# A change to a kernel

A Trainium2 kernel in raw Bass. Each change is traced through the code before it is run; then its result is given, and at the end why.

## The inputs

From the reference program:

~~~python
kernel_name = 'mk_decoder_preln_d2_seqx_r8_4de48b'
~~~

The reference program's inputs, by name, type and shape:

~~~text
x: float32 [64, 64, 256]
ctx_512: float32 [64, 64, 64]
L0_attn_norm_scale: float32 [256]
L0_attn_in_proj_w: float32 [256, 1284]
L0_attn_conv_weight: float32 [4, 512]
L0_attn_conv_bias: float32 [512]
L0_attn_A_log: float32 [4]
L0_attn_dt_bias: float32 [4]
L0_attn_D: float32 [512]
L0_attn_out_proj_w: float32 [512, 256]
L0_xattn_Wq: float32 [2048, 256]
L0_xattn_w_kc_q: float32 [16, 128, 192]
L0_xattn_w_kc_kv: float32 [16, 128, 64]
L0_xattn_W_qr: float32 [16, 192, 64]
L0_xattn_W_kr: float32 [16, 64, 64]
L0_xattn_Wo: float32 [256, 2048]
L0_ffn_Wr: float32 [256, 7]
L0_ffn_br: float32 [7]
L0_ffn_gate_bias: float32 [7]
L0_ffn_Wup: float32 [7, 256, 256]
L0_ffn_bup: float32 [7, 256]
L0_ffn_Wgate: float32 [7, 256, 256]
L0_ffn_bgate: float32 [7, 256]
L0_ffn_Wdown: float32 [7, 256, 256]
L0_ffn_bdown: float32 [7, 256]
L0_ffn_Wsu: float32 [256, 256]
L0_ffn_bsu: float32 [256]
L0_ffn_Wsg: float32 [256, 256]
L0_ffn_bsg: float32 [256]
L0_ffn_Wsd: float32 [256, 256]
L0_ffn_bsd: float32 [256]
L1_attn_time_decay: float32 [256]
L1_attn_time_first: float32 [256]
L1_attn_time_mix_key: float32 [1, 1, 256]
L1_attn_time_mix_value: float32 [1, 1, 256]
L1_attn_time_mix_receptance: float32 [1, 1, 256]
L1_attn_Wk: float32 [256, 256]
L1_attn_Wv: float32 [256, 256]
L1_attn_Wr: float32 [256, 256]
L1_attn_Wo: float32 [256, 256]
L1_ffn_gate_w: float32 [64, 256]
L1_ffn_mask_up_w: float32 [8, 256, 8]
L1_ffn_gate_proj_w: float32 [8, 176, 256]
L1_ffn_up_proj_w: float32 [8, 176, 256]
L1_ffn_down_proj_w: float32 [8, 256, 176]
L1_ffn_inv_map: int32 [8, 8]
~~~

## The kernel

This version passes the check below. Parts that the changes do not touch are left out, as marked.

~~~python
from contextlib import ExitStack
import numpy as np
import concourse.bass as bass
from concourse import mybir
ALU = mybir.AluOpType
ACT = mybir.ActivationFunctionType
F32 = mybir.dt.float32
U32 = mybir.dt.uint32
NJ = 70
I32 = mybir.dt.int32
AX = mybir.AxisListType.X
P = 128
NT = 32
TB = 2
NB = 4
NBLK = NT // TB
NTH = 4
LATER = 16
ON_ACT = (False, False)
BEHIND = (1, 2, 1, 2)
ARENA = 5680
SMALL = 400
LANE_BANKS = [(0, 1), (2, 3), (4, 5), (6, 7)]
NH = 16
NEG = -1.0e38
class Call:
    def __init__(self, select, args, kwargs):
        self.select, self.args, self.kwargs = select, args, kwargs
    def on(self, eng):
        return self.select(eng)(*self.args, **self.kwargs)
class Made(Call):
    def __init__(self, fn, ns):
        self.fn, self.ns, self.args = fn, ns, (None, None, None)
    def on(self, eng):
        return self.ns if isinstance(eng, Lengths) else self.fn(eng)
def op(select, *args, **kwargs):
    return Call(select, args, kwargs)
def width(ap):
    n = 1
    for d in ap.shape[1:]:
        n *= d
    return n
def volume(ap):
    return ap.shape[0] * width(ap)
def pointers(args):
    return sum(not isinstance(a, (int, float)) and a is not None and len(a.shape) == 2 and a.shape[1] == 1
               for a in args)
class Lengths:
    def matmul(self, out, lhsT, rhs, **_):
        return max(4 * width(rhs) / 2.4, 214) * (0.5 if lhsT.shape[0] == 32 else 1)
    def transpose(self, out, in_, ident):
        return width(out) / 1.2
    def activation(self, out, in_, func, bias=0.0, scale=1.0, **_):
        return 70 + width(out) / 1.2 + 93 * pointers([bias, scale])
    def tensor_scalar(self, out, in0, scalar1, scalar2, *_):
        return 65 + width(out) / 0.96 / (2 if "SB" in str(in0.space) else 1) + 65 * min(1, pointers([scalar1, scalar2]))
    def scalar_tensor_tensor(self, out, in0, scalar, *_):
        return 65 + width(out) / 0.96 + 65 * pointers([scalar])
    def flat(self, out, *_):
        return 68 + width(out) / 0.96
    def reciprocal(self, out, in_):
        return 68 + 6.25 * width(out)
    def reduce(self, out, in_, *_):
        return 68 + width(in_) / 0.96
    def match_replace(self, out, *_):
        return 136 + width(out) / 0.96
    def scan(self, out, *_):
        return 68 + width(out) / 0.96
    def dma_start(self, out, in_):
        return 60
# ... lines 71 to 74 left out
    def tensor_tensor(self, out, in0, in1, how):
        return 150 + width(out) * (2.1 if how != ALU.pow else 250)
    def tensor_scalar(self, out, *_):
        return 150 + width(out) * 1.5
    def memset(self, out, _):
        return 40 + width(out) * 0.85
    def indirect_dma_start(self, *_):
        return 1000
TABLES = {ACT.Exp: 1, ACT.Silu: 2, ACT.Ln: 3}
TABLE_NS = 1283
SWITCH_NS = 1283
LAG = {"pe": 197, "act": 150, "dve": 128, "pool": 90, "sp": 2500}
PE_LAG = 125
class Ins:
    def __init__(self, queue, call, after, lane, job):
        self.queue, self.call, self.after, self.lane, self.job = queue, call, after, lane, job
        self.sem, self.step, self.value, self.end, self.used = None, 1, 0, None, False
class Queue:
    def __init__(self, name, sem, lengths):
        self.name, self.sem, self.lengths = name, sem, lengths
        self.lanes, self.pending, self.lane, self.job = {}, {}, -1, 0
        self.order = []
    def wait(self, *tokens):
        self.pending.setdefault(self.lane, []).extend(x for x in tokens if x is not None)
    def put(self, call, *tokens):
        self.wait(*tokens)
        ins = Ins(self, call, self.pending.pop(self.lane, []), self.lane, self.job)
        ins.sem = self.sem
        self.lanes.setdefault(self.lane, []).append(ins)
        return ins
    def dma(self, call, sem, *tokens):
        ins = self.put(call, *tokens)
        ins.sem, ins.step, ins.used = sem, 16, True
        return ins
    @property
    def last(self):
        lane = self.lanes.get(self.lane)
        return lane[-1] if lane else None
# ... lines 113 to 125 left out
class ArrayClock:
    WINDOW = 4096 / 1.2
    def __init__(self):
        self.at, self.busy, self.cold = 0, 0.0, True
# ... lines 130 to 142 left out
def order(queues):
    clock = {q: 0.0 for q in queues}
    heads = {(q, lane): 0 for q in queues for lane in q.lanes}
    ready = {}
# ... lines 147 to 150 left out
    def other(ins):
        t = TABLES.get(ins.call.args[2], 0) if ins.queue.name == "act" else 0
        return t if t != table[0] else 0
    left = sum(len(v) for q in queues for v in q.lanes.values())
    while left:
        best = None
        for (q, lane), n in heads.items():
            ins = q.lanes[lane][n] if n < len(q.lanes[lane]) else None
            if ins is None:
                continue
            at = ready.get(ins)
            if at is None:
                at = 0.0
                for dep in ins.after:
                    if dep.end is None:
                        at = None
                        break
                    at = max(at, dep.end + (LAG["sp"] if dep.step == 16 else LAG[dep.queue.name]) + (PE_LAG if q.name == "pe" else 0))
                if at is None:
                    continue
                ready[ins] = at
            key = (max(at, clock[q]) + (SWITCH_NS if other(ins) else 0), ins.job)
            if best is None or key < best[0]:
                best = (key, q, lane, ins)
        assert best is not None, "the lanes wait for each other"
        (start, _), q, lane, ins = best
        heads[(q, lane)] += 1
        length = ins.call.on(q.lengths)
        if other(ins):
            table[0] = other(ins)
            start += TABLE_NS - SWITCH_NS
        clock[q] = clk.run(start, length) if q.name == "pe" else start + length
        ins.end = clock[q]
        if q.name == "sp":
            moving = max(moving, clock[q]) + 4 * volume(ins.call.args[0]) / 330
            ins.end = moving
        q.order.append(ins)
        left -= 1
    for q in queues:
        for ins in q.order:
            for dep in ins.after:
                dep.used = True
    for q in queues:
        for ins in q.order:
            if ins.used:
                counts[id(ins.sem)] = counts.get(id(ins.sem), 0) + ins.step
                ins.value = counts[id(ins.sem)]
    return max(clock.values())
CONSTS = {"ident": 128, "tri": 128, "gt": 128, "cos": 64, "sin": 64, "mv": 64, "mk": 8, "mg": 8, "eid": 1,
          "lt": 128, "one": 128, "jj": 70}
PARAMS = {
    "w_in": 2 * 1284, "nscale": 2, "convw": 16, "convb": 4, "dskip": 4, "alog": 4, "dtb": 4, "w_out": 4 * 256,
    "rb": 7, "gb": 7, "mix": 6, "tdf": 4, "w_kvro": 8 * 256,
}
def build(nc, t, out):
    ctx = ExitStack()
    with ctx:
        def sb(name, n, parts=P, dt=F32):
            return ctx.enter_context(nc.sbuf_tensor(name, [parts, n], dt))
        sems = {}
        def sem(name):
            if name not in sems:
                sems[name] = ctx.enter_context(nc.semaphore(name))
            return sems[name]
        SB = {n: sb("c_" + n, w) for n, w in {**CONSTS, **PARAMS}.items() if n not in ("w_in", "w_out")}
        EARLY = sb("EARLY", 2568 + 1024 + 2048 + 2048)
        SB["w_in"], SB["w_out"] = EARLY[:, 0:2568], EARLY[:, 2568:3592]
        X = sb("X", NT * 256)[:, :].rearrange("p (t c) -> p t c", t=NT)
        Aw = EARLY[:, 3592:5640].rearrange("p (k n) -> p k n", k=2)
        Bw = EARLY[:, 5640:7688].rearrange("p (h n) -> p h n", h=8)
        BIG = sb("BIG", 12448)
        acst = sb("acst", 64)
        mhalf = sb("mhalf", 8)
        td65 = sb("td65", 2 * NB * 65)
        zrow = sb("zrow", 256)
        om = sb("om", 6)
        invt = sb("invt", 64, 64, I32)
        MS = sb("MS", 224)[:, :].rearrange("p (e t) -> p e t", e=7)
        PR = sb("PR", 256)[:, :].rearrange("p (e t) -> p e t", e=8)
# ... lines 230 to 232 left out
        hd = nc.dram_tensor("rows_by_token", (NT * P, 256), F32).ap()
        hs_d = nc.dram_tensor("rows_by_slot", (NJ * P, 256), F32).ap()
        ys_d = nc.dram_tensor("results_by_slot", (NJ * P, 256), F32).ap()
# ... lines 236 to 238 left out
        banks = [ctx.enter_context(nc.psum_tensor(f"ps{i}", [P, 512], F32)) for i in range(8)]
        def program():
            T = Queue("pe", sem("s_pe"), Lengths())
            V = Queue("dve", sem("s_dve"), Lengths())
            A = Queue("act", sem("s_act"), Lengths())
            G = Queue("pool", sem("s_pool"), PoolLengths())
            S = Queue("sp", sem("s_sp"), Lengths())
            queues = (T, V, A, G, S)
            ident = SB["ident"][:, :]
            loads = {}
            def load(name, dst, src, wait=()):
                s = sem("l_" + name)
                S.wait(*wait)
                loads[name] = S.dma(op(lambda e: e.dma_start, dst, src), s)
            xsem = []
            def turn_of(job, lane="loads"):
                S.lane, S.job = (lane, job) if job else (-1, 0)
            def load_x(n):
                xsem.append(S.dma(op(lambda e: e.dma_start, X[:, 4 * n:4 * n + 4, :],
                    t["x"][512 * n:512 * n + 512, :].rearrange("(t p) c -> p t c", p=P)),
                      sem(f"l_x{n}")))
# ... lines 260 to 268 left out
            ROUTED = BIG[:, 0:10752].rearrange("p (a e n) -> p a e n", a=3, e=7)
            SHARED = BIG[:, 10752:12288]
            UP, UG, UD = (SHARED[:, 512 * n:512 * n + 512].rearrange("p (k n) -> p k n", k=2) for n in range(3))
            moe_b = BIG[:, 12288:12320].rearrange("p (a e k) -> p a e k", a=2, e=8)
            moe_r = BIG[:, 12320:12334].rearrange("p (k n) -> p k n", k=2)
            WG = BIG[:, 0:5632].rearrange("p (k n) -> p k n", k=2)
            WD = BIG[:, 5632:8448].rearrange("p (k n) -> p k n", k=11)
            MG = BIG[0:64, 8448:11264]
            MW = BIG[:, 11264:11392].rearrange("p (k n) -> p k n", k=2)
            GW = BIG[:, 11392:11520].rearrange("p (k n) -> p k n", k=2)
            PM = BIG[0:64, 11520:11584]
# ... lines 280 to 287 left out
            def mm(out_ap, lhsT, rhs, start, stop):
                return op(lambda e: e.matmul, out_ap, lhsT, rhs, start=start, stop=stop, skip_group_check=True)
# ... lines 290 to 300 left out
            class Thread:
                def __init__(self, i):
                    self.i, self.done, self.at = i, [], 0
                    self.banks = LANE_BANKS[i]
                    self.arena = arenas[i]
                    self.free = {b: None for b in self.banks}
                    self.csem = sem(f"s_ctx{i}")
                    self.esem = (sem(f"s_ea{i}"), sem(f"s_eb{i}"))
                    self.rsem, self.wsem, self.gsem = sem(f"s_rd{i}"), sem(f"s_wr{i}"), sem(f"s_sw{i}")
                def bank(self):
                    b = self.banks[self.at % len(self.banks)]
                    self.at += 1
                    T.wait(self.free[b])
                    return b, banks[b]
                def start(self, blk=None, rank=0):
                    jobs[0] += 1
                    for q in queues:
                        q.lane, q.job = self.i, jobs[0]
                    self.ao = self.so = 0
                    for q in (V, G, S, A):
                        q.wait(*self.done)
                    if blk is not None:
                        for q in (V, G):
                            q.wait(*xdone.get(blk, ()))
                def cut(self, n, parts=P):
                    self.ao += n
                    assert self.ao <= ARENA, self.ao
                    return self.arena[0:parts, self.ao - n:self.ao]
                def sm(self, n):
                    self.so += n
                    assert self.so <= SMALL, self.so
                    return stores[self.i][:, self.so - n:self.so]
                def end(self, blk=None):
                    self.done = [q.last for q in (T, V, A, G)]
                    if blk is not None:
                        xdone[blk] = list(self.done)
                    for q in queues:
                        q.lane, q.job = -1, 0
            xdone = {}
            threads = [Thread(i) for i in range(NTH)]
            def norm(th, blk, hview, rms=None, on_act=False):
# ... lines 342 to 373 left out
                return a
            def turned(th, h, ready, dst):
                b, ps = th.bank()
                T.wait(loads["ident"])
                for k in range(2):
                    for i in range(TB):
                        tok = T.put(op(lambda e: e.transpose, ps[:, k * 256 + i * P:k * 256 + i * P + P],
                    h[:, i, k * P:k * P + P], ident), ready)
                th.free[b] = c = A.put(op(lambda e: e.activation, dst, ps[:, :].rearrange("p (k n) -> p k n", k=2)
                    if len(dst.shape) == 3 else
                    ps[:, :].rearrange("p (k b s) -> p k b s", k=2, b=NB),
                    ACT.Copy), tok)
                return c
            def stage1(th, blk):
# ... lines 388 to 394 left out
                BC = th.cut(512).rearrange("p (f n) -> p f n", f=2)
# ... lines 396 to 453 left out
                th.free[b] = bc_ok = A.put(op(lambda e: e.activation,
                    BC[:, :, :], ps[:, :].rearrange("p (f n) -> p f n", f=2), ACT.Copy), tok)
                T.wait(loads["tri"])
                for i in range(TB):
                    ts = slice(i * P, i * P + P)
                    xt = (hl, h)[i].rearrange("p t (a n) -> p (t a) n", a=2)
                    Gh = (hT.rearrange("p k n -> p (k n)"), g2nd)[i].rearrange("p (f n) -> p f n", f=4)
                    E = cv[:, 2 * i:2 * i + 2, :].rearrange("p a (b n) -> p (a b) n", b=2)
# ... lines 462 to 467 left out
                    xt[:, :, :], ps[:, :].rearrange("p (f n) -> p f n", f=4), ACT.Copy), tok)
                    G.wait(dt_ok, loads["gt"], bc_mm)
                    for f in range(4):
                        gh = G.put(op(lambda e: e.tensor_scalar, Gh[:, f, :], SB["gt"][:, :],
# ... lines 472 to 474 left out
                    th.free[b] = cm = V.put(op(lambda e: e.tensor_tensor, cbm, ps2[:, 0:P], SB["tri"][:, :], ALU.mult),
                                            cb, loads["tri"])
# ... lines 477 to 500 left out
            def products(th, hf):
# ... lines 502 to 511 left out
                L = {}
# ... lines 513 to 550 left out
            def ctx_rows(th, blk, dst):
                for e2 in range(2):
                    ct = S.dma(op(lambda e: e.dma_start, dst[64 * e2:64 * e2 + 64, :, :],
                                  t["ctx"][NB * blk:NB * blk + NB, :, :].rearrange("b l d -> l b d")), th.csem)
                return ct
            def row_softmax(th, src, dst, mxs, sms, groups, tok, scale=1.0, n=64):
                v = V.put(op(lambda e: e.tensor_reduce, mxs, src, AX, ALU.max), tok)
                free = v = V.put(op(lambda e: e.tensor_tensor, dst, src, mxs.unsqueeze(2).broadcast_to([P, groups, n]),
                    ALU.subtract), v)
                a = A.put(op(lambda e: e.activation, dst, dst, ACT.Exp, scale=scale), v)
                v = V.put(op(lambda e: e.tensor_reduce, sms, dst, AX, ALU.add), a)
                return free, V.put(op(lambda e: e.reciprocal, sms, sms), v)
            def stage2(th, blk):
# ... lines 564 to 566 left out
                BD = th.cut(512).rearrange("p (b d) -> p b d", b=NB)
                BDT = th.cut(512).rearrange("p (b d) -> p b d", b=NB)
# ... lines 569 to 574 left out
                PT = pt_.rearrange("p (h n) -> p h n", h=8)
# ... lines 576 to 579 left out
                r1 = G.put(op(lambda e: e.tensor_tensor, R1[:, :, :], CT[:, :, :], cosb, ALU.mult), ct, loads["cos"], loads["sin"])
# ... lines 581 to 605 left out
                turned_p, pv_read, p_ok, pt = [None] * 2, [None], [None] * 2, [None]
                def scores(i, g):
                    b, ps = th.bank()
                    for q in range(4):
                        for b2 in range(2):
                            tok = T.put(mm(ps[64 * b2:64 * b2 + 64, q * P:q * P + P],
                                           qT[:, 4 * g + q, i * P + 64 * b2:i * P + 64 * b2 + 64],
                                           BDT[:, 2 * i + b2, :], True, True), qk, kt)
                    dst = Pm[:, 4 * g:4 * g + 4, :].rearrange("p h (e l) -> p (h e) l", e=2)
                    V.wait(turned_p[g])
                    fr, v = row_softmax(th, ps[:, :].rearrange("p (h l) -> p h l", h=8), dst,
                                        mxs[i][:, 8 * g:8 * g + 8], sms[i][:, 8 * g:8 * g + 8], 8, tok)
                    th.free[b] = fr
                    p_ok[g] = G.put(op(lambda e: e.tensor_tensor, dst, dst,
                                       sms[i][:, 8 * g:8 * g + 8].unsqueeze(2).broadcast_to([P, 8, 64]), ALU.mult), v)
                def turn(g):
                    b, ps = th.bank()
                    for q in range(4):
                        tok = T.put(op(lambda e: e.transpose, ps[:, q * P:q * P + P], Pm[:, 4 * g + q, :], ident),
                                    p_ok[g])
                    turned_p[g] = tok
                    A.wait(pv_read[0])
                    th.free[b] = pt[0] = A.put(op(lambda e: e.activation, PT[:, 4 * g:4 * g + 4, :],
                                                  ps[:, :].rearrange("p (h n) -> p h n", h=4), ACT.Copy), tok)
# ... lines 630 to 653 left out
            def load_moe():
                w = ()
                load("shared", SHARED, t["moe_w"][:, 7, :], w)
                load("moe_r", moe_r, t["moe_r"], w)
                load("moe_b", moe_b, t["moe_b"], w)
                load("rb", SB["rb"][:, :], t["rb"])
                load("gb", SB["gb"][:, :], t["gb"])
                load("bdn", bdn[:, :], t["bdn"], w)
            def load_routed(a, *wait):
                load(f"moe{a}", ROUTED[:, a, :, :], t["moe_w"][:, 0:7, a * 512:a * 512 + 512], wait)
            def move_lane(th):
                load_routed(0, *th.done)
                load_routed(1, *th.done)
                th.arena = EARLY
                th.done = [x for o in threads for x in o.done] + th.done
# ... lines 669 to 708 left out
            def shared_later(th, blk):
                th.start(blk)
                t0 = blk * TB
                h = th.cut(512).rearrange("p (t c) -> p t c", t=TB)
                hT = th.cut(512).rearrange("p (k n) -> p k n", k=2)
                ld = S.dma(op(lambda e: e.dma_start, h[:, :, :],
                              hd[t0 * P:(t0 + TB) * P, :].rearrange("(t p) c -> p t c", p=P)), th.rsem, rows_st[blk])
                ht = turned(th, h, ld, hT[:, :, :])
                shared_expert(th, t0, hT, ht)
                th.end(blk)
                moe_last.extend(th.done)
# ... lines 720 to 759 left out
            def clear_slots():
                z = G.put(op(lambda e: e.memset, zrow[:, :], 0.0))
                hv = hs_d.rearrange("(j p) c -> p j c", p=P)
                for c in range(0, NJ, 14):
                    cleared.append(S.dma(op(lambda e: e.dma_start, hv[:, c:c + 14, :],
                                            zrow[:, :].unsqueeze(1).broadcast_to([P, 14, 256])), sem("s_clr"), z))
# ... lines 766 to 844 left out
            def expert_load(q, lane, row, j):
                def fn(eng):
                    regs[q.name, lane, j % 2] = eng.value_load(tei[0:1, row, j:j + 1], min_val=0,
                                                        max_val=3072 if row == 0 else 12)
                return Made(fn, 300)
            def expert_mm(lane, j, out_ap, lhsT, base, start, stop):
                return Made(lambda eng: eng.matmul(out_ap, lhsT, BIG[:, bass.ds(regs["pe", lane, j % 2] + base, 256)],
                                                   start=start, stop=stop, skip_group_check=True), 427)
            def expert_act(lane, j, out_ap, in_ap, func, base):
                m = Made(lambda eng: eng.activation(out_ap, in_ap, func,
                                                    bias=BIG[:, bass.ds(regs["act", lane, j % 2] + base, 1)]), 280)
                m.args = (None, None, func)
                return m
            def experts(th, js):
                th.start()
                B = {}
# ... lines 861 to 867 left out
                for step, (src, dst, w0, out) in enumerate((("hT", "u", 0, "uT"), ("uT", "g", 3584, "z"),
                                                            ("z", "h", 7168, None))):
                    for j in js:
# ... lines 871 to 873 left out
                        b, ps = th.bank()
                        T.wait(B[j][src + "_ok"])
                        for k in range(2):
                            tok = T.put(expert_mm(th.i, j, ps[:, 0:256], B[j][src][:, k * P:k * P + P],
# ... lines 878 to 902 left out
                th.done.append(stored[-1])
            def turn_rows(th, bj, src, dst, ready):
                b, ps = th.bank()
                for k in range(2):
                    tok = T.put(op(lambda e: e.transpose, ps[:, k * P:k * P + P], bj[src][:, k * P:k * P + P], ident),
                                ready)
                th.free[b] = bj[dst + "_ok"] = A.put(op(lambda e: e.activation, bj[dst], ps[:, 0:256], ACT.Copy), tok)
# ... lines 910 to 924 left out
            def stage4(th, blk):
# ... lines 926 to 930 left out
                def p4(n):
                    flat[n] = pad()
                    return flat[n].rearrange("p (k b s) -> p k b s", k=2, b=NB)
                f4 = lambda: th.cut(512).rearrange("p (k b s) -> p k b s", k=2, b=NB)
                H = p4("H")
# ... lines 936 to 938 left out
                C = mx[1]
                D = h.rearrange("p k (b s) -> p k b s", b=NB)
# ... lines 941 to 968 left out
                pv, cu = slice(0, 64), slice(1, 65)
                v = V.put(op(lambda e: e.tensor_tensor_scan, flat["MX"], td65[:, :], flat["K"], NEG, ALU.add, ALU.max),
                          k1, td_ok)
                mxo = v
                for k in range(2):
                    e1 = V.put(op(lambda e: e.scalar_tensor_tensor, E1[:, k, :, cu], MX[:, k, :, pv], tdn[:, k:k + 1],
                    MX[:, k, :, cu], ALU.add, ALU.subtract), mxo)
                ee1 = A.put(op(lambda e: e.activation, E1[:, :, :, cu], E1[:, :, :, cu], ACT.Exp), e1)
                g = G.put(op(lambda e: e.tensor_tensor, E2[:, :, :, cu], K[:, :, :, cu], MX[:, :, :, cu], ALU.subtract), mxo)
                ee2 = A.put(op(lambda e: e.activation, E2[:, :, :, cu], E2[:, :, :, cu], ACT.Exp), g)
                V.wait(vok)
                for k in range(2):
                    c = V.put(op(lambda e: e.scalar_tensor_tensor, C[:, k, :, :], K[:, k, :, cu], tfn[:, k:k + 1],
                    MX[:, k, :, pv], ALU.add, ALU.max))
                for k in range(2):
                    d = V.put(op(lambda e: e.scalar_tensor_tensor, D[:, k, :, :], K[:, k, :, cu], tfn[:, k:k + 1],
                    C[:, k, :, :], ALU.add, ALU.subtract), c)
                g = G.put(op(lambda e: e.tensor_tensor, C[:, :, :, :], MX[:, :, :, pv], C[:, :, :, :], ALU.subtract), d)
                e2 = A.put(op(lambda e: e.activation, D[:, :, :, :], D[:, :, :, :], ACT.Exp), d)
                e1 = A.put(op(lambda e: e.activation, C[:, :, :, :], C[:, :, :, :], ACT.Exp), g)
                gv = G.put(op(lambda e: e.tensor_tensor, GV[:, :, :, cu], E2[:, :, :, cu], Vv[:, :, :, :], ALU.mult), ee2, vok)
                den = V.put(op(lambda e: e.tensor_tensor_scan, flat["H"], flat["E1"], flat["E2"], 0.0, ALU.mult, ALU.add),
# ... lines 991 to 1002 left out
                d1 = V.put(op(lambda e: e.scalar_tensor_tensor, q2, q0, 1.0, q2, ALU.add, ALU.mult), d1)
                d1 = V.put(op(lambda e: e.reciprocal, q2, q2), d1)
                oo = V.put(op(lambda e: e.tensor_tensor, q1, q1, q2, ALU.mult), d1, o3)
                oT = C.rearrange("p k b s -> p k (b s)")
# ... lines 1007 to 1009 left out
                        tok = T.put(mm(ps[:, i * 256:i * 256 + 256], oT[:, k, i * P:i * P + P], kvro[:, 3, k, :],
                                       k == 0, k == 1), oo)
                th.free[b] = V.put(op(lambda e: e.tensor_tensor,
                    X[:, t0:t0 + TB, :], ps[:, :].rearrange("p (t n) -> p t n", t=TB), X[:, t0:t0 + TB, :], ALU.add), tok)
                th.end(blk)
            def stage5(th, blk):
                th.start(blk)
                t0 = blk * TB
                hq = th.cut(1024).rearrange("p (t g a kd) -> p t g a kd", t=TB, g=4, a=2)
                QB = th.cut(1024).rearrange("p (t g n) -> p t g n", t=TB, g=4)
                CT = th.cut(256).rearrange("p (b d) -> p b d", b=NB)
                CK = th.cut(128).rearrange("p (t l) -> p t l", t=TB)
                BK = th.cut(1024).rearrange("p (t k l) -> p t k l", t=TB, k=8)
                BV = th.cut(288).rearrange("p (b q c) -> p b q c", b=NB, q=4)
                Pm = [th.cut(512).rearrange("p (k l) -> p k l", k=8) for _ in range(2)]
                hqf = hq.rearrange("p t g a kd -> p (t g a kd)")
                PT = [hqf[:, 512 * n:512 * n + 512].rearrange("p (k l) -> p k l", k=4) for n in range(2)]
                O = th.cut(512).rearrange("p (t c) -> p t c", t=TB)
                ct = ctx_rows(th, blk, CT)
                ct = S.dma(op(lambda e: e.dma_start, CK[:, :, :], t["ctxT"][t0:t0 + TB, :, :].rearrange("t p l -> p t l")),
                           th.csem)
                z = G.put(op(lambda e: e.memset, QB[:, :, :, :], 0.0))
                mk = SB["mk"][:, :].unsqueeze(2).broadcast_to([P, 8, 64])
                G.wait(loads["mk"], loads["mv"])
                for i in range(TB):
                    bk = G.put(op(lambda e: e.tensor_tensor, BK[:, i, :, :], CK[:, i, :].unsqueeze(1).broadcast_to([P, 8, 64]),
                    mk, ALU.mult), ct)
                for j in range(NB):
                    bv = G.put(op(lambda e: e.tensor_tensor, BV[:, j, :, 0:16],
                                  CT[:, j, :].rearrange("p (q c) -> p q c", q=4),
                                  SB["mv"][:, :].rearrange("p (q c) -> p q c", q=4), ALU.mult))
                bv = G.put(op(lambda e: e.tensor_scalar, BV[:, :, :, 16:18].rearrange("p b q c -> p (b q) c"),
                              SB["mv"][:, 0:9:8].unsqueeze(1).broadcast_to([P, 4 * NB, 2]), 1.0, 1.0,
                              ALU.mult, ALU.mult))
                def views(i, x):
                    x = None if x is None else x.rearrange("p (k g d) -> p g k d", k=8, g=4)
                    return [(hq[:, i, :, a, :].rearrange("p g (k d) -> p g k d", k=8), x) for a in range(2)]
                hn = norm(th, blk, views, on_act=ON_ACT[1])
                for i in range(TB):
                    b, ps = th.bank()
                    for g in range(4):
                        tok = T.put(op(lambda e: e.transpose, ps[:, g * P:g * P + P],
                    hq[:, i, g, :, :].rearrange("p a n -> p (a n)"), ident), hn)
                    for e2 in range(2):
                        rows = slice(64 * e2, 64 * e2 + 64)
                        qb = A.put(op(lambda e: e.activation,
                    QB[rows, i, :, rows], ps[:, :].rearrange("p (g n) -> p g n", g=4)[rows, :, rows], ACT.Copy),
                            tok, z)
                    th.free[b] = qb
                ptr, tr = [None] * 2, [None] * 2
                mxs = [th.sm(32).rearrange("p (g k) -> p g k", g=4) for _ in range(TB)]
                sms = [th.sm(32).rearrange("p (g k) -> p g k", g=4) for _ in range(TB)]
                def scores(i, g):
                    b, ps = th.bank()
                    tok = T.put(mm(ps[:, :], QB[:, i, g, :], BK[:, i, :, :], True, True), qb, bk)
                    src, m = ps[:, :].rearrange("p (k l) -> p k l", k=8), mxs[i][:, g, :]
                    v = V.put(op(lambda e: e.tensor_reduce, m, src, AX, ALU.max), tok, tr[g % 2])
                    th.free[b] = v = V.put(op(lambda e: e.tensor_tensor, Pm[g % 2][:, :, :], src,
                                              m.unsqueeze(2).broadcast_to([P, 8, 64]), ALU.subtract), v)
                    return A.put(op(lambda e: e.activation, Pm[g % 2][:, :, :], Pm[g % 2][:, :, :], ACT.Exp,
                                    scale=8.0 ** -0.5), v)
                units = [(i, g) for i in range(TB) for g in range(4)]
                v = scores(*units[0])
                for n, (i, g) in enumerate(units):
                    vn = scores(*units[n + 1]) if n + 1 < len(units) else None
                    b, ps = th.bank()
                    for q in range(4):
                        tr[g % 2] = tok = T.put(op(lambda e: e.transpose, ps[:, q * P:q * P + P],
                                                   Pm[g % 2][:, 2 * q:2 * q + 2, :].rearrange("p k l -> p (k l)"),
                                                   ident), v)
                    A.wait(ptr[g % 2])
                    th.free[b] = pt = A.put(op(lambda e: e.activation, PT[g % 2][:, :, :],
                                               ps[:, :].rearrange("p (k l) -> p k l", k=4), ACT.Copy), tok)
                    b, ps = th.bank()
                    ov = ps[:, 0:144].rearrange("p (b q c) -> p b q c", b=2, q=4)
                    for q in range(4):
                        ptr[g % 2] = tok = T.put(mm(ov[:, :, q, :], PT[g % 2][:, q, :], BV[:, 2 * i:2 * i + 2, q, :],
                                                    True, True), pt, bv)
                    for b2 in range(2):
                        rows = slice(64 * b2, 64 * b2 + 64)
                        o = V.put(op(lambda e: e.reciprocal, sms[i][rows, g, :].rearrange("p (q c) -> p q c", q=4),
                                     ov[rows, b2, :, 16:18]), tok)
                    for b2 in range(2):
                        rows = slice(64 * b2, 64 * b2 + 64)
                        o = V.put(op(lambda e: e.tensor_tensor,
                                     O[rows, i, :].rearrange("p (q e g d) -> p q e g d", q=4, e=2, g=4)[:, :, :, g, :],
                                     ov[rows, b2, :, 0:16].rearrange("p q (e d) -> p q e d", e=2),
                                     sms[i][rows, g, :].rearrange("p (q e) -> p q e", q=4).unsqueeze(3)
                                     .broadcast_to([64, 4, 2, 8]), ALU.mult), o)
                    th.free[b] = o
                    v = vn
                    if g == 3:
                        G.put(op(lambda e: e.tensor_tensor, X[:, t0 + i, :], X[:, t0 + i, :], O[:, i, :], ALU.add), o)
                th.end(blk)
            def load_ffn():
                w = tuple(moe_last)
                load("WG", WG, t["wg"].rearrange("p (k n) -> p k n", k=2), w)
                load("MW", MW, t["mw"].rearrange("p (k n) -> p k n", k=2), w)
                load("GW", GW, t["gw"].rearrange("p (k n) -> p k n", k=2), w)
                load("WD", WD, t["wd"].rearrange("p (k n) -> p k n", k=11), w)
            def prep_ffn(th):
# ... lines 1111 to 1114 left out
                v = V.put(op(lambda e: e.tensor_tensor, f[:, 2, :], f[:, 0, :], f[:, 1, :], ALU.add), v)
                v = V.put(op(lambda e: e.tensor_scalar, f[:, 3, :], f[:, 2, :], 0.0, 63.0, ALU.max, ALU.min), v)
                pm = V.put(op(lambda e: e.tensor_scalar, PM, f[:, 3, :], SB["eid"][0:64, 0:1], None, ALU.is_equal),
                           v, loads["eid"], *moe_last)
                for g in range(8):
                    b, ps = th.bank()
# ... lines 1121 to 1123 left out
                    th.free[b] = v = V.put(op(lambda e: e.tensor_scalar, MG[:, g * 352:g * 352 + 352], ps[0:64, 0:352],
                    SB["mg"][0:64, g:g + 1], None, ALU.mult),
                                           tok, loads["mg"])
                ffn_ok.extend((pm, v))
                th.end()
            ffn_ok = []
            def stage6(th, blk):
# ... lines 1131 to 1135 left out
                sc, we, t8 = r(64), r(64), r(8)
                mx = th.sm(32)
                weT = th.cut(256, 64)
                soT = th.cut(256, 64)
                s8 = th.cut(8 * 16).rearrange("p (a t g) -> p a t g", a=8, t=TB)
                fl, nz = r(64), r(64)
                sg = th.cut(2 * 176).rearrange("p (a n) -> p a n", a=2)
                AG = th.cut(1408)
                AT = th.cut(1408).rearrange("p (k n) -> p k n", k=11)
# ... lines 1145 to 1257 left out
        T, V, A, G, S = program()
# ... lines 1259 to 1262 left out
        def _(eng):
            S.play(eng)
            for ins in S.order + G.order:
                if ins.step == 16:
                    totals[id(ins.sem)] = (ins.sem, ins.value)
            for s_, value in totals.values():
                eng.wait_ge(s_, value)
        @block.tensor
        def _(eng):
            T.play(eng)
        @block.vector
        def _(eng):
            V.play(eng)
        @block.scalar
        def _(eng):
            A.play(eng)
        @block.gpsimd
        def _(eng):
            G.play(eng)
def plan(lanes, products, stage1, stage2, stage3, move_lane, shared_later, tables, scatter, experts, stage4, stage5,
         load_ffn, prep_ffn, stage6):
    turn = [0]
    def lane(n=NTH):
        turn[0] += 1
        return lanes[turn[0] % n]
    for d in range(NBLK + BEHIND[1]):
        if d in (0, 1):
# ... lines 1290 to 1318 left out
def constants():
    i = np.arange(128)
    same = (i[:, None] // 64) == (i[None, :] // 64)
    f = np.float32
    inv = (f(1.0) / np.power(f(10000.0), np.arange(0, 64, 2, dtype=f) / f(64))).astype(f)
    fr = np.arange(64, dtype=f)[:, None] * inv[None, :]
    s, c = np.repeat(np.sin(fr), 2, axis=-1).astype(f), np.repeat(np.cos(fr), 2, axis=-1).astype(f)
    s[:, :32] = -s[:, :32]
    col = np.arange(64)
    return {
        "ident": np.eye(128, dtype=f),
        "tri": (same & (i[:, None] <= i[None, :])).astype(f),
        "gt": (same & (i[:, None] > i[None, :])).astype(f),
        "cos": np.ascontiguousarray(np.concatenate([c, c])), "sin": np.ascontiguousarray(np.concatenate([s, s])),
        "mv": ((i[:, None] // 64) == ((col[None, :] // 8) % 2)).astype(f),
        "mk": (((i[:, None] % 64) // 8) == np.arange(8)[None, :]).astype(f),
        "mg": (((i[:, None] % 64) // 8) == np.arange(8)[None, :]).astype(f),
        "eid": i[:, None].astype(f),
        "lt": (i[:, None] < i[None, :]).astype(f),
        "one": np.ones((128, 128), f),
        "jj": np.ascontiguousarray(np.broadcast_to((np.arange(NJ, dtype=f) * 128)[None, :], (128, NJ))),
    }
def kernel(**inputs):
    import concourse.bacc as bacc
    from concourse.bass_utils import run_bass_kernel_spmd
    a = {k: np.asarray(v) for k, v in inputs.items()}
    def ks(w, k=2):
        n = w.shape[-1]
        return w.reshape(k, 128, n).transpose(1, 0, 2).reshape(128, k * n)
    def rep(v):
        return np.broadcast_to(v.reshape(1, -1), (128, v.size))
    L0 = lambda n: a["L0_" + n]
    L1 = lambda n: a["L1_" + n]
# ... lines 1352 to 1369 left out
    ar["wo"] = L0("xattn_Wo").reshape(256, 16, 128).transpose(2, 1, 0)
    up = np.concatenate([L0("ffn_Wup"), L0("ffn_Wsu")[None]])
    ga = np.concatenate([L0("ffn_Wgate"), L0("ffn_Wsg")[None]])
    dn = np.concatenate([L0("ffn_Wdown"), L0("ffn_Wsd")[None]])
    w = np.stack([up, ga, dn]).reshape(3, 8, 2, 128, 256)
    ar["moe_w"] = w.transpose(3, 1, 0, 2, 4).reshape(128, 8, 1536)
    bb = np.stack([np.concatenate([L0("ffn_bup"), L0("ffn_bsu")[None]]),
                   np.concatenate([L0("ffn_bgate"), L0("ffn_bsg")[None]])])
    ar["moe_b"] = bb.reshape(2, 8, 2, 128).transpose(3, 0, 1, 2)
    ar["bdn"] = np.concatenate([L0("ffn_bdown"), L0("ffn_bsd")[None]])
    ar["moe_r"] = L0("ffn_Wr").reshape(2, 128, 7).transpose(1, 0, 2)
    ar["rb"] = rep(L0("ffn_br"))
    ar["gb"] = rep(L0("ffn_gate_bias"))
    mixes = np.stack([L1("attn_time_mix_key"), L1("attn_time_mix_value"), L1("attn_time_mix_receptance")])
    ar["mix"] = mixes.reshape(3, 2, 128).transpose(2, 0, 1).reshape(128, 6)
    ar["tdf"] = np.stack([L1("attn_time_decay"), L1("attn_time_first")]).reshape(4, 128).T
# ... lines 1386 to 1395 left out
    for name, v in ar.items():
        v = np.ascontiguousarray(v)
        arrays["in_" + name] = v
        aps[name] = nc.dram_tensor("in_" + name, v.shape, mybir.dt.from_np(v.dtype), kind="ExternalInput").ap()
    out = nc.dram_tensor("out_0", (4096, 256), F32, kind="ExternalOutput").ap()
# ... lines 1401 to 1404 left out
~~~

## The check

Each version is built for the chip and then run in the instruction-level simulator with its race detector on. The run must end, and the outputs must be finite and agree with the reference within bounds. A version can fail by a data race, a semaphore race, a deadlock, NaN or inf, wrong values, a read of memory that it has not written, or a refusal by the build. The simulator fills memory that was never written with NaN and refuses most reads of bytes that still belong to an earlier tile.

## Change 1, to the kernel above

~~~diff
--- before.py
+++ after.py
@@ -196,7 +196,7 @@
                 counts[id(ins.sem)] = counts.get(id(ins.sem), 0) + ins.step
                 ins.value = counts[id(ins.sem)]
     return max(clock.values())
-CONSTS = {"ident": 128, "tri": 128, "gt": 128, "cos": 64, "sin": 64, "mv": 64, "mk": 8, "mg": 8, "eid": 1,
+CONSTS = {"ident": 128, "tri": 128, "gt": 128, "cos": 64, "sin": 64, "mv": 64, "mk": 4, "mg": 8, "eid": 1,
           "lt": 128, "one": 128, "jj": 70}
 PARAMS = {
     "w_in": 2 * 1284, "nscale": 2, "convw": 16, "convb": 4, "dskip": 4, "alog": 4, "dtb": 4, "w_out": 4 * 256,
@@ -1016,11 +1016,11 @@
                 th.start(blk)
                 t0 = blk * TB
                 hq = th.cut(1024).rearrange("p (t g a kd) -> p t g a kd", t=TB, g=4, a=2)
-                QB = th.cut(1024).rearrange("p (t g n) -> p t g n", t=TB, g=4)
+                QB = th.cut(512).rearrange("p (t g n) -> p t g n", t=TB, g=4)
                 CT = th.cut(256).rearrange("p (b d) -> p b d", b=NB)
                 CK = th.cut(128).rearrange("p (t l) -> p t l", t=TB)
-                BK = th.cut(1024).rearrange("p (t k l) -> p t k l", t=TB, k=8)
-                BV = th.cut(288).rearrange("p (b q c) -> p b q c", b=NB, q=4)
+                BK = th.cut(512).rearrange("p (t k l) -> p t k l", t=TB, k=4)
+                BV = th.cut(288).rearrange("p (b k c) -> p b k c", b=NB, k=8)
                 Pm = [th.cut(512).rearrange("p (k l) -> p k l", k=8) for _ in range(2)]
                 hqf = hq.rearrange("p t g a kd -> p (t g a kd)")
                 PT = [hqf[:, 512 * n:512 * n + 512].rearrange("p (k l) -> p k l", k=4) for n in range(2)]
@@ -1028,18 +1028,17 @@
                 ct = ctx_rows(th, blk, CT)
                 ct = S.dma(op(lambda e: e.dma_start, CK[:, :, :], t["ctxT"][t0:t0 + TB, :, :].rearrange("t p l -> p t l")),
                            th.csem)
-                z = G.put(op(lambda e: e.memset, QB[:, :, :, :], 0.0))
-                mk = SB["mk"][:, :].unsqueeze(2).broadcast_to([P, 8, 64])
+                mk = SB["mk"][:, :].unsqueeze(2).broadcast_to([P, 4, 64])
                 G.wait(loads["mk"], loads["mv"])
                 for i in range(TB):
-                    bk = G.put(op(lambda e: e.tensor_tensor, BK[:, i, :, :], CK[:, i, :].unsqueeze(1).broadcast_to([P, 8, 64]),
+                    bk = G.put(op(lambda e: e.tensor_tensor, BK[:, i, :, :], CK[:, i, :].unsqueeze(1).broadcast_to([P, 4, 64]),
                     mk, ALU.mult), ct)
                 for j in range(NB):
-                    bv = G.put(op(lambda e: e.tensor_tensor, BV[:, j, :, 0:16],
-                                  CT[:, j, :].rearrange("p (q c) -> p q c", q=4),
-                                  SB["mv"][:, :].rearrange("p (q c) -> p q c", q=4), ALU.mult))
-                bv = G.put(op(lambda e: e.tensor_scalar, BV[:, :, :, 16:18].rearrange("p b q c -> p (b q) c"),
-                              SB["mv"][:, 0:9:8].unsqueeze(1).broadcast_to([P, 4 * NB, 2]), 1.0, 1.0,
+                    bv = G.put(op(lambda e: e.tensor_tensor, BV[:, j, :, 0:8],
+                                  CT[:, j, :].rearrange("p (k d) -> p k d", k=8),
+                                  SB["mv"][:, :].rearrange("p (k d) -> p k d", k=8), ALU.mult))
+                bv = G.put(op(lambda e: e.tensor_scalar, BV[:, :, :, 8],
+                              SB["mv"][:, 0:64:8].unsqueeze(1).broadcast_to([P, NB, 8]), 1.0, 1.0,
                               ALU.mult, ALU.mult))
                 def views(i, x):
                     x = None if x is None else x.rearrange("p (k g d) -> p g k d", k=8, g=4)
@@ -1053,52 +1052,70 @@
                     for e2 in range(2):
                         rows = slice(64 * e2, 64 * e2 + 64)
                         qb = A.put(op(lambda e: e.activation,
-                    QB[rows, i, :, rows], ps[:, :].rearrange("p (g n) -> p g n", g=4)[rows, :, rows], ACT.Copy),
-                            tok, z)
+                    QB[rows, i, :, :], ps[:, :].rearrange("p (g n) -> p g n", g=4)[rows, :, rows], ACT.Copy),
+                            tok)
                     th.free[b] = qb
                 ptr, tr = [None] * 2, [None] * 2
-                mxs = [th.sm(32).rearrange("p (g k) -> p g k", g=4) for _ in range(TB)]
-                sms = [th.sm(32).rearrange("p (g k) -> p g k", g=4) for _ in range(TB)]
-                def scores(i, g):
-                    b, ps = th.bank()
-                    tok = T.put(mm(ps[:, :], QB[:, i, g, :], BK[:, i, :, :], True, True), qb, bk)
-                    src, m = ps[:, :].rearrange("p (k l) -> p k l", k=8), mxs[i][:, g, :]
-                    v = V.put(op(lambda e: e.tensor_reduce, m, src, AX, ALU.max), tok, tr[g % 2])
-                    th.free[b] = v = V.put(op(lambda e: e.tensor_tensor, Pm[g % 2][:, :, :], src,
-                                              m.unsqueeze(2).broadcast_to([P, 8, 64]), ALU.subtract), v)
-                    return A.put(op(lambda e: e.activation, Pm[g % 2][:, :, :], Pm[g % 2][:, :, :], ACT.Exp,
-                                    scale=8.0 ** -0.5), v)
-                units = [(i, g) for i in range(TB) for g in range(4)]
-                v = scores(*units[0])
-                for n, (i, g) in enumerate(units):
-                    vn = scores(*units[n + 1]) if n + 1 < len(units) else None
+                mxs, sms = th.sm(16), th.sm(32)
+                def scores(i, gp):
+                    two = [th.bank() for _ in range(2)]
+                    for g2 in range(2):
+                        for kh in range(2):
+                            for b2 in range(2):
+                                rows = slice(64 * b2 + 32 * kh, 64 * b2 + 32 * kh + 32)
+                                tok = T.put(mm(two[kh][1][64 * b2:64 * b2 + 64, 256 * g2:256 * g2 + 256],
+                                               QB[rows, i, 2 * gp + g2, :], BK[rows, i, :, :], True, True), qb, bk)
+                    es = []
+                    for kh in range(2):
+                        b, ps = two[kh]
+                        src, m = ps[:, :].rearrange("p (k l) -> p k l", k=8), mxs[:, 8 * kh:8 * kh + 8]
+                        v = V.put(op(lambda e: e.tensor_reduce, m, src, AX, ALU.max), tok, tr[kh])
+                        th.free[b] = v = V.put(op(lambda e: e.tensor_tensor, Pm[kh][:, :, :], src,
+                                                  m.unsqueeze(2).broadcast_to([P, 8, 64]), ALU.subtract), v)
+                        es.append(A.put(op(lambda e: e.activation, Pm[kh][:, :, :], Pm[kh][:, :, :], ACT.Exp,
+                                           scale=8.0 ** -0.5), v))
+                    return es
+                def turn(kh, ready):
                     b, ps = th.bank()
                     for q in range(4):
-                        tr[g % 2] = tok = T.put(op(lambda e: e.transpose, ps[:, q * P:q * P + P],
-                                                   Pm[g % 2][:, 2 * q:2 * q + 2, :].rearrange("p k l -> p (k l)"),
-                                                   ident), v)
-                    A.wait(ptr[g % 2])
-                    th.free[b] = pt = A.put(op(lambda e: e.activation, PT[g % 2][:, :, :],
+                        tr[kh] = tok = T.put(op(lambda e: e.transpose, ps[:, q * P:q * P + P],
+                                                Pm[kh][:, 2 * q:2 * q + 2, :].rearrange("p k l -> p (k l)"), ident),
+                                             ready)
+                    A.wait(ptr[kh])
+                    th.free[b] = pt = A.put(op(lambda e: e.activation, PT[kh][:, :, :],
                                                ps[:, :].rearrange("p (k l) -> p k l", k=4), ACT.Copy), tok)
+                    return pt
+                def values(i, gp, kh, pt):
                     b, ps = th.bank()
-                    ov = ps[:, 0:144].rearrange("p (b q c) -> p b q c", b=2, q=4)
+                    ov = ps[:, 0:144].rearrange("p (b k c) -> p b k c", b=2, k=8)
                     for q in range(4):
-                        ptr[g % 2] = tok = T.put(mm(ov[:, :, q, :], PT[g % 2][:, q, :], BV[:, 2 * i:2 * i + 2, q, :],
-                                                    True, True), pt, bv)
+                        h0 = 4 * kh + 2 * (q % 2)
+                        ptr[kh] = tok = T.put(mm(ov[:, :, 2 * q:2 * q + 2, :].rearrange("p b k c -> p b (k c)"),
+                                                 PT[kh][:, q, :],
+                                                 BV[:, 2 * i:2 * i + 2, h0:h0 + 2, :].rearrange("p b k c -> p b (k c)"),
+                                                 True, True), pt, bv)
+                    s8 = sms[:, 16 * (gp % 2) + 8 * kh:16 * (gp % 2) + 8 * kh + 8]
                     for b2 in range(2):
                         rows = slice(64 * b2, 64 * b2 + 64)
-                        o = V.put(op(lambda e: e.reciprocal, sms[i][rows, g, :].rearrange("p (q c) -> p q c", q=4),
-                                     ov[rows, b2, :, 16:18]), tok)
+                        o = V.put(op(lambda e: e.reciprocal, s8[rows, :], ov[rows, b2, :, 8]), tok)
                     for b2 in range(2):
                         rows = slice(64 * b2, 64 * b2 + 64)
                         o = V.put(op(lambda e: e.tensor_tensor,
-                                     O[rows, i, :].rearrange("p (q e g d) -> p q e g d", q=4, e=2, g=4)[:, :, :, g, :],
-                                     ov[rows, b2, :, 0:16].rearrange("p q (e d) -> p q e d", e=2),
-                                     sms[i][rows, g, :].rearrange("p (q e) -> p q e", q=4).unsqueeze(3)
-                                     .broadcast_to([64, 4, 2, 8]), ALU.mult), o)
+                                     O[rows, i, :].rearrange("p (k g d) -> p g k d", k=8, g=4)[
+                                         :, 2 * gp:2 * gp + 2, 4 * kh:4 * kh + 4, :],
+                                     ov[rows, b2, :, 0:8].rearrange("p (g k) d -> p g k d", g=2),
+                                     s8[rows, :].rearrange("p (g k) -> p g k", g=2).unsqueeze(3)
+                                     .broadcast_to([64, 2, 4, 8]), ALU.mult), o)
                     th.free[b] = o
-                    v = vn
-                    if g == 3:
+                    return o
+                units = [(i, gp) for i in range(TB) for gp in range(2)]
+                ex = scores(*units[0])
+                for n, (i, gp) in enumerate(units):
+                    pts = [turn(kh, ex[kh]) for kh in range(2)]
+                    ex = scores(*units[n + 1]) if n + 1 < len(units) else None
+                    for kh in range(2):
+                        o = values(i, gp, kh, pts[kh])
+                    if gp == 1:
                         G.put(op(lambda e: e.tensor_tensor, X[:, t0 + i, :], X[:, t0 + i, :], O[:, i, :], ALU.add), o)
                 th.end(blk)
             def load_ffn():
@@ -1331,7 +1348,7 @@
         "gt": (same & (i[:, None] > i[None, :])).astype(f),
         "cos": np.ascontiguousarray(np.concatenate([c, c])), "sin": np.ascontiguousarray(np.concatenate([s, s])),
         "mv": ((i[:, None] // 64) == ((col[None, :] // 8) % 2)).astype(f),
-        "mk": (((i[:, None] % 64) // 8) == np.arange(8)[None, :]).astype(f),
+        "mk": (((i[:, None] % 32) // 8) == np.arange(4)[None, :]).astype(f),
         "mg": (((i[:, None] % 64) // 8) == np.arange(8)[None, :]).astype(f),
         "eid": i[:, None].astype(f),
         "lt": (i[:, None] < i[None, :]).astype(f),
~~~

### Trace

1. The hunks, in order.
- `CONSTS`: the `mk` width goes from 8 to 4 floats.
- stage5 cuts: QB 1024 to 512, BK 1024 to 512 with k=4, BV the same 288 floats viewed as (b, k=8, c=9).
- The QB memset `z` is gone. The BK and BV builds on Pool get new shapes, and the ones column moves to index 8.
- The QB copy writes only the matching 64 tokens and drops the wait on `z`.
- `mxs` and `sms` shrink to 16 and 32 floats. `scores` now fills two banks through 32-row matmuls. `turn` and `values` are new functions, over four units (i, gp).
- `constants()`: `mk` is rebuilt modulo 32, with 4 columns.

2. Space. The cuts printed in stage5 fall by 1024 floats, to 1024+512+256+128+512+288+1024+512 = 4256 of `ARENA = 5680`. Small storage asks 48 where it asked 128. The lines inside norm are left out, but they are unchanged. `mk` in `constants()` is (128, 4), which agrees with SB["mk"] of width 4. Its printed reader broadcasts to [P, 4, 64], and `mg` is a separate constant.

3. Is all of QB written without the memset? QB is now [P, 2, 4, 64]. For each i, e2=0 writes partitions 0-63 and e2=1 writes 64-127, all four g and all 64 columns, from `[rows, :, rows]`, shape [64, 4, 64]. Two trips of i cover all 512 floats. Could the copy overtake an earlier user of the arena? `start` puts `th.done` on A as well as on V, G and S, so the dropped `z` carried no guard that A lacks. T waits on `qb`, the last copy, before it reads QB.

4. Pool side. The first BK product inherits the waits on `done`, `mk`, `mv` and `ct`. `ct` is the last of the three csem DMAs, with its full cumulative value, so CT and CK have landed. The BV products follow on the same queue without a wait of their own. They read DMA data already waited for and no earlier Pool output; the ones column reads only `mv`. Per j, the BV write is [P,8,8] in 0:8 of each 9. The last write is [P,4,8] at column 8 from `mv` 0:64:8, eight columns. Every one of the 4*8*9 elements is filled. All operands are in SBUF, which Pool can access.

5. Score values. Partition 64b+8k+d holds head k. Rows 64*b2+32*kh to +32 hold heads 4kh to 4kh+3 of sequence b2. `(i % 32)//8 == column` selects kk in 0..3 there, so BK gives head 4kh+kk at columns kk*64+l. lhsT is [32,64], rhs is [32,4,64], and the output is [64,256] at column 256*g2. The two g2 halves fill 512 columns, one bank. Both b2 fill all 128 partitions. Nothing is left unwritten for the reduce.

6. Are these row tiles legal? K=32 starts at 0, 32, 64 and 96, and M=64 starts at 0 or 64. The Trainium skill's tensor engine page accepts operand starts at 0/32/64/96. The danger is two different row tiles writing one bank and quadrant. Bank kh=0 takes row tile 0 into partitions 0-63 and row tile 64 into 64-127. Bank kh=1 takes tiles 32 and 96 the same way. Within any bank × quadrant only one row tile writes; the g2 pair repeats that same tile. The PSUM page's measured collision for row tiles is within one bank × quadrant. AWS's guide, as quoted there, is wider and speaks of the whole bank, so some doubt remains about a stricter check.

7. start=True at g2=1 clears the written-bits over the bank's quadrants after g2=0 wrote. Data stays, and no later matmul adds to it. The four `values` matmuls each use start and stop on disjoint columns, so the same holds.

8. Does one token cover eight matmuls over distinct row groups? The tensor engine page says matmuls complete in program order, concurrent tiles included. `tok` is the last matmul, and V waits for it before reading either bank.

9. Banks, first unit; call the lane's pair a, b. `scores` takes a and b, with both free tokens pending until the first matmul consumes them. turn(0) takes a, waiting for its V subtract; turn(1) takes b. `scores` for n=1 takes a, b after both PT copies. values(0) takes a, and values(1) takes b after the n=1 subtracts. turn for n=1 then waits for each bank's final V multiply. In the last unit `scores` is skipped, and values wait directly on the PT copies. Can this cycle? `scores` n=1 needs only copies of unit 0, and values of unit 0 need only subtracts of n=1, whose other wait is `tr[kh]` from unit 0. No dependency points forward, and each function consumes its waits within the lane.

10. Pm[kh] reuse. The reduce of unit n+1 waits on `tr[kh]`, the last transpose reading Pm[kh], and the subtract follows it. The exp had finished before those transposes. PT[kh] reuse is guarded by `A.wait(ptr[kh])`, the last values matmul. The first PT writes overlay hq: all hq transposes precede `tok` in PE order, and PE completes in order.

11. Could shared `mxs` be overwritten too early? The next reduce waits on matmuls that wait on both PT copies, which follow transposes, exps and therefore both subtracts. The subtract itself waits for its reduce. `sms` alternates by gp with a slice per kh. Each multiply waits on the second reciprocal, which finishes after the first. By reuse in a later unit, T's bank wait has passed that multiply.

12. Value layout. Pm group 4*g2+kk makes q=0 heads 0,1 of g2=0, q=1 heads 2,3, q=2 and q=3 the same for g2=1. `h0 = 4*kh + 2*(q % 2)` matches. The parity mask sends transposed partitions 0-63 to h0 and 64-127 to h0+1. Output and rhs are both [128,2,18]; the inner 2 by 9 has steps 9 and 1, so it merges. The largest column is 143.

13. The reciprocal takes [64,8] at step 9 from PSUM. The multiply has one PSUM input, and its shapes are all [64,2,4,8]: O in (k g d) order at g 2gp.., k 4kh.., ov index 4*g2+kk, and s8 likewise. gp 0 and 1 times kh 0 and 1 write all 256 columns of O[:, i, :]. The X add follows the kh=1 multiply of gp=1, the last of eight on in-order V, so it covers earlier O writes. `end` collects that add.

14. Weighing. No printed line gives a fault in masks, coverage or waits. The riskiest new access is the 32-row matmul set sharing banks `two[kh]`. It closes with `rows = slice(64 * b2 + 32 * kh, ...)` paired with output partitions `64 * b2`, one row tile per quadrant. What remains is builder strictness at row 96 or over row tiles in one bank. The forecast is that the version passes.

Verdict before the run: it passes the check (chance of passing: 87 in 100).

### Result

The version passed the check.

## Why change 1 passed

A near version failed with a data race:

~~~text
PsumBankConflict: PSUM bank conflict (core 0): PE WRITE(ps4) and the earlier PE WRITE(ps4) both use PSUM bank 4, partitions 0-31, and nothing orders them: the earlier instruction is PE instruction #3938 and engine PE is only synchronized with PE instructions through #3934. PSUM collision: two Tensor Engine matmuls from different row tiles (stationary operands at SBUF partitions 0 and 32, tiling mode 32x64) write the same PSUM bank quadrant (partitions 0-63 and 0-63) without ordering. The PE array runs different row tiles of one tiling mode concurrently; on trn2 this is NRT error 1004 (PSUM_COLLISION) at 4 or more fp32 columns per matmul and silently wrong sums at 1-2 columns.
[cut]
~~~

From that version to this one (the hunks that bear on the fault; 2 others are left out):

~~~diff
--- before.py
+++ after.py
@@ -1057,50 +1057,64 @@
                     th.free[b] = qb
                 ptr, tr = [None] * 2, [None] * 2
-                mxs = [th.sm(32).rearrange("p (g k) -> p g k", g=4) for _ in range(TB)]
-                sms = [th.sm(32).rearrange("p (g k) -> p g k", g=4) for _ in range(TB)]
-                def scores(i, g):
-                    b, ps = th.bank()
+                mxs, sms = th.sm(16), th.sm(32)
+                def scores(i, gp):
+                    two = [th.bank() for _ in range(2)]
+                    for g2 in range(2):
+                        for kh in range(2):
+                            for b2 in range(2):
+                                rows = slice(64 * b2 + 32 * kh, 64 * b2 + 32 * kh + 32)
+                                tok = T.put(mm(two[kh][1][64 * b2:64 * b2 + 64, 256 * g2:256 * g2 + 256],
+                                               QB[rows, i, 2 * gp + g2, :], BK[rows, i, :, :], True, True), qb, bk)
+                    es = []
                     for kh in range(2):
-                        for b2 in range(2):
-                            rows = slice(64 * b2 + 32 * kh, 64 * b2 + 32 * kh + 32)
-                            tok = T.put(mm(ps[64 * b2:64 * b2 + 64, 256 * kh:256 * kh + 256], QB[rows, i, g, :],
-                                           BK[rows, i, :, :], True, True), qb, bk)
-                    src, m = ps[:, :].rearrange("p (k l) -> p k l", k=8), mxs[i][:, g, :]
-                    v = V.put(op(lambda e: e.tensor_reduce, m, src, AX, ALU.max), tok, tr[g % 2])
-                    th.free[b] = v = V.put(op(lambda e: e.tensor_tensor, Pm[g % 2][:, :, :], src,
-                                              m.unsqueeze(2).broadcast_to([P, 8, 64]), ALU.subtract), v)
-                    return A.put(op(lambda e: e.activation, Pm[g % 2][:, :, :], Pm[g % 2][:, :, :], ACT.Exp,
-                                    scale=8.0 ** -0.5), v)
-                units = [(i, g) for i in range(TB) for g in range(4)]
-                v = scores(*units[0])
-                for n, (i, g) in enumerate(units):
-                    vn = scores(*units[n + 1]) if n + 1 < len(units) else None
+                        b, ps = two[kh]
+                        src, m = ps[:, :].rearrange("p (k l) -> p k l", k=8), mxs[:, 8 * kh:8 * kh + 8]
+                        v = V.put(op(lambda e: e.tensor_reduce, m, src, AX, ALU.max), tok, tr[kh])
+                        th.free[b] = v = V.put(op(lambda e: e.tensor_tensor, Pm[kh][:, :, :], src,
+                                                  m.unsqueeze(2).broadcast_to([P, 8, 64]), ALU.subtract), v)
+                        es.append(A.put(op(lambda e: e.activation, Pm[kh][:, :, :], Pm[kh][:, :, :], ACT.Exp,
+                                           scale=8.0 ** -0.5), v))
+                    return es
+                def turn(kh, ready):
                     b, ps = th.bank()
                     for q in range(4):
-                        tr[g % 2] = tok = T.put(op(lambda e: e.transpose, ps[:, q * P:q * P + P],
-                                                   Pm[g % 2][:, 2 * q:2 * q + 2, :].rearrange("p k l -> p (k l)"),
-                                                   ident), v)
-                    A.wait(ptr[g % 2])
-                    th.free[b] = pt = A.put(op(lambda e: e.activation, PT[g % 2][:, :, :],
+                        tr[kh] = tok = T.put(op(lambda e: e.transpose, ps[:, q * P:q * P + P],
+                                                Pm[kh][:, 2 * q:2 * q + 2, :].rearrange("p k l -> p (k l)"), ident),
+                                             ready)
+                    A.wait(ptr[kh])
+                    th.free[b] = pt = A.put(op(lambda e: e.activation, PT[kh][:, :, :],
                                                ps[:, :].rearrange("p (k l) -> p k l", k=4), ACT.Copy), tok)
+                    return pt
+                def values(i, gp, kh, pt):
                     b, ps = th.bank()
-                    ov = ps[:, 0:144].rearrange("p (b q c) -> p b q c", b=2, q=4)
+                    ov = ps[:, 0:144].rearrange("p (b k c) -> p b k c", b=2, k=8)
                     for q in range(4):
-                        ptr[g % 2] = tok = T.put(mm(ov[:, :, q, :], PT[g % 2][:, q, :], BV[:, 2 * i:2 * i + 2, q, :],
-                                                    True, True), pt, bv)
+                        h0 = 4 * kh + 2 * (q % 2)
+                        ptr[kh] = tok = T.put(mm(ov[:, :, 2 * q:2 * q + 2, :].rearrange("p b k c -> p b (k c)"),
+                                                 PT[kh][:, q, :],
+                                                 BV[:, 2 * i:2 * i + 2, h0:h0 + 2, :].rearrange("p b k c -> p b (k c)"),
+                                                 True, True), pt, bv)
+                    s8 = sms[:, 16 * (gp % 2) + 8 * kh:16 * (gp % 2) + 8 * kh + 8]
                     for b2 in range(2):
                         rows = slice(64 * b2, 64 * b2 + 64)
-                        o = V.put(op(lambda e: e.reciprocal, sms[i][rows, g, :].rearrange("p (q c) -> p q c", q=4),
-                                     ov[rows, b2, :, 16:18]), tok)
+                        o = V.put(op(lambda e: e.reciprocal, s8[rows, :], ov[rows, b2, :, 8]), tok)
                     for b2 in range(2):
                         rows = slice(64 * b2, 64 * b2 + 64)
                         o = V.put(op(lambda e: e.tensor_tensor,
-                                     O[rows, i, :].rearrange("p (q e g d) -> p q e g d", q=4, e=2, g=4)[:, :, :, g, :],
-                                     ov[rows, b2, :, 0:16].rearrange("p q (e d) -> p q e d", e=2),
-                                     sms[i][rows, g, :].rearrange("p (q e) -> p q e", q=4).unsqueeze(3)
-                                     .broadcast_to([64, 4, 2, 8]), ALU.mult), o)
+                                     O[rows, i, :].rearrange("p (k g d) -> p g k d", k=8, g=4)[
+                                         :, 2 * gp:2 * gp + 2, 4 * kh:4 * kh + 4, :],
+                                     ov[rows, b2, :, 0:8].rearrange("p (g k) d -> p g k d", g=2),
+                                     s8[rows, :].rearrange("p (g k) -> p g k", g=2).unsqueeze(3)
+                                     .broadcast_to([64, 2, 4, 8]), ALU.mult), o)
                     th.free[b] = o
-                    v = vn
-                    if g == 3:
+                    return o
+                units = [(i, gp) for i in range(TB) for gp in range(2)]
+                ex = scores(*units[0])
+                for n, (i, gp) in enumerate(units):
+                    pts = [turn(kh, ex[kh]) for kh in range(2)]
+                    ex = scores(*units[n + 1]) if n + 1 < len(units) else None
+                    for kh in range(2):
+                        o = values(i, gp, kh, pts[kh])
+                    if gp == 1:
                         G.put(op(lambda e: e.tensor_tensor, X[:, t0 + i, :], X[:, t0 + i, :], O[:, i, :], ALU.add), o)
                 th.end(blk)
~~~

The place most easily broken is the set of 32-row score matmuls. For one `b2`, the two `kh` values give row tiles 32 partitions apart, and both write partitions `64 * b2:64 * b2 + 64`.

The near version had one bank, `ps[64 * b2:64 * b2 + 64, 256 * kh:256 * kh + 256]`. Stationary rows 0 and 32 then wrote different columns of partitions 0-63 in one bank, with no wait between them. The message reports exactly this: row tiles at 0 and 32, mode 32x64, `ps4`. Its pair is likely `kh=0` and `kh=1` at `b2=0`.

Here `two = [th.bank() for _ in range(2)]` and `two[kh][1]` give each `kh` its own bank, and the columns follow `g2`. Bank `two[0]` gets rows 0 into partitions 0-63 and rows 64 into 64-127. Bank `two[1]` gets rows 32 and 96 likewise. Both `g2` trips repeat the same row tile, so each bank quadrant sees one.

The rule comes from the message, and the PSUM page measures the same collision per bank and quadrant. The AWS guide quoted on that page words the limit by whole bank. The simulator accepts two row tiles in different quadrants, which settles nothing about the chip.

The trace in hindsight. The forecast was right. Step 6 decided it: it paired each row tile with its output quadrant in each bank, the exact difference from the near version.

Step 9 is false in its two uses of "only". "`scores` n=1 needs only copies of unit 0" omits the matmuls' waits on `qb, bk`. The other is "values of unit 0 need only subtracts of n=1". The matmul in `values` also waits on `pt, bv`, and `tr[kh]` is a wait of the reduce, not of the subtract. Those extra waits point back to earlier work, so the conclusion of no cycle stands.

The pass settles the doubt of steps 6 and 14 for the build and the simulator: a row start of 96 is accepted, and so are two row tiles in one bank on different quadrants. The whole-bank wording remains open for a chip, not run. Step 2 did not see the lines inside norm.

To carry over. When a full-height matmul is split into 32-row matmuls, list for each one the stationary start partition, PSUM bank and output quadrants: two different row tiles of one tiling mode must not write one bank quadrant without a wait or an explicit drain between them, even in disjoint columns.
